# A change to a kernel

A Trainium2 kernel in raw Bass. Each change is traced through the code before it is run; then its result is given, and at the end why.

## The inputs

From the reference program:

~~~python
kernel_name = 'mk_xattn_seq_d2_seqx_r4_44d6f7'
~~~

The reference program's inputs, by name, type and shape:

~~~text
x: float32 [2, 512, 320]
ctx_768: float32 [2, 1024, 192]
L0_xattn_Wq: float32 [320, 320]
L0_xattn_Wk: float32 [192, 320]
L0_xattn_Wv: float32 [192, 320]
L0_xattn_Wq_ca: float32 [4, 320]
L0_xattn_Wk_ca: float32 [192, 320]
L0_xattn_Wv_ca: float32 [192, 320]
L0_xattn_Wout: float32 [320, 320]
L0_xattn_b_out: float32 [320]
L1_xattn_n1_g: float32 [320]
L1_xattn_n1_b: float32 [320]
L1_xattn_q1: float32 [320, 320]
L1_xattn_k1: float32 [320, 320]
L1_xattn_v1: float32 [320, 320]
L1_xattn_o1_w: float32 [320, 320]
L1_xattn_o1_b: float32 [320]
L1_xattn_n2_g: float32 [320]
L1_xattn_n2_b: float32 [320]
L1_xattn_q2: float32 [320, 320]
L1_xattn_k2: float32 [192, 320]
L1_xattn_v2: float32 [192, 320]
L1_xattn_o2_w: float32 [320, 320]
L1_xattn_o2_b: float32 [320]
L1_xattn_n3_g: float32 [320]
L1_xattn_n3_b: float32 [320]
L1_xattn_ff_w1: float32 [320, 2560]
L1_xattn_ff_b1: float32 [2560]
L1_xattn_ff_w2: float32 [1280, 320]
L1_xattn_ff_b2: float32 [320]
~~~

## The kernel

This version passes the check below.

~~~python
import numpy as np
import concourse.bass as bass
from concourse import mybir
F32 = mybir.dt.float32
F32R = mybir.dt.float32r
ALU = mybir.AluOpType
ACT = mybir.ActivationFunctionType
AX = mybir.AxisListType
B, SQ, D = 2, 512, 320
SK, DC = 1024, 192
TOK = B * SQ
TT = TOK // 128
FTILES = [(0, 128), (128, 128), (256, 64)]
KF = len(FTILES)
CT, CP = 2, 96
NCA = 4
UQ = DC
H0, D0 = 8, 40
H1, D1 = 20, 16
FF = 4 * D
FT = FF // 128
EPS = 1e-5
RING = 4
PRING = 4
SBANKS = (4, 5, 6)
SPREAD = {1: ((0, 3), (3, 4)), 2: ((0, 1), (1, 3), (3, 4))}
OBANK = 7
class Attention:
    def __init__(self, name, heads, d, width, terms_q, terms_k, nq, qt, keys, lead):
        self.name, self.heads, self.d = name, heads, d
        self.width = width
        self.g = 128 // width
        self.pairs = self.g // 2
        self.groups = B * heads // self.g
        self.terms_q, self.terms_k = terms_q, terms_k
        self.rows = max(96, d * len(terms_q))
        self.nq, self.qt, self.nqt = nq, qt, nq // qt
        self.keys = keys
        self.kt = -(-keys // 128)
        self.size = [min(128, keys - 128 * t) for t in range(self.kt)]
        self.chunks = [(c, min(512, keys - c)) for c in range(0, keys, 512)]
        self.items = [(j, q, c) for j in range(self.g) for q in range(self.nqt) for c in range(len(self.chunks))]
        self.per_step = len(self.items) // self.kt
        self.lead = lead
        self.cols = self.g * self.nqt
        self.scale = float(d) ** -0.5
        self.shift = 2
        self.loops = (self.groups - 2) // 3
        assert self.kt < lead < 2 * self.kt + 1 and len(self.items) % self.kt == 0
HH_L = (0, 0, 1)
H_LH = (0, 1, 0)
HHLL = (0, 0, 1, 1)
HLHL = (0, 1, 0, 1)
A_MAIN = Attention("main", H0, D0, 64, HH_L, H_LH, SQ, 128, SK - NCA, 13)
A_CA = Attention("ca", H0, D0, 64, HH_L, H_LH, UQ, 96, SQ, 6)
A_SELF = Attention("self", H1, D1, 32, HHLL, HLHL, SQ, 128, SQ, 7)
A_CROSS = Attention("cross", H1, D1, 32, HHLL, HLHL, SQ, 128, SK, 12)
class At:
    def __init__(self, loop, off):
        self.loop, self.off = loop, off
        self.slot = off % 3
    def plus(self, k):
        return At(self.loop, self.off + k)
    def times(self, per, k=0):
        return self.loop * (3 * per) + (self.off * per + k)
    def turn(self, per, k=0):
        return self.loop * per + ((self.off // 3 + 1) * per + k)
def build(nc, ins, out_dram):
    at = [16512]
    def place(name, shape, dt=F32, offset=None):
        size = int(np.prod(shape[1:])) * 4
        if offset is None:
            offset = at[0]
            at[0] += -(-size // 32) * 32
        return nc.alloc_sbuf_tensor_at(name, shape, dt, offset=offset)
    def region(size):
        start = at[0]
        at[0] += size
        return start
    ident = place("ident", [128, 128])
    params = place("params", [128, 38])
    brows = place("brows", [128, 4, D])
    onehot = place("onehot", [CP, 2, SQ])
    hmask = place("hmask", [128, KF, H0 * NCA])
    w_s0 = place("w_s0", [128, KF, D])
    w_s1 = place("w_s1", [128, KF, D])
    w_s2 = place("w_s2", [128, KF, D])
    w_pad_a = place("w_pad_a", [128, 5, D])
    w_pad_b = place("w_pad_b", [128, 5, D])
    act_t = place("act_t", [128, KF, TOK])
    resid = place("resid", [128, TT, D])
    r1 = region(max(16384 + 4 * 2560 + 2 * 2560, 20480 + 6144))
    ctx_t = place("ctx_t", [CP, CT, B * SK], offset=r1)
    w_k0 = place("w_k0", [CP, CT, D], offset=r1 + 16384)
    w_v0 = place("w_v0", [CP, CT, D], offset=r1 + 18944)
    w_k2 = place("w_k2", [CP, CT, D], offset=r1 + 21504)
    w_v2 = place("w_v2", [CP, CT, D], offset=r1 + 24064)
    w_kca = place("w_kca", [CP, CT, D], offset=r1 + 26624)
    w_vca = place("w_vca", [CP, CT, D], offset=r1 + 29184)
    out_t = place("out_t", [128, 10, SQ], offset=r1)
    ca_t = place("ca_t", [128, 8, UQ], offset=r1 + 20480)
    r2 = region(3 * 8192 + 3 * 16384 + 3 * 4096 + PRING * 4096)
    q_st = [place(f"q_st{s}", [128, 2048], F32R, offset=r2 + 8192 * s) for s in range(3)]
    k_st = [place(f"k_st{s}", [128, 4096], F32R, offset=r2 + 24576 + 16384 * s) for s in range(3)]
    v_st = [place(f"v_st{s}", [128, 8, 128], F32, offset=r2 + 73728 + 4096 * s) for s in range(3)]
    probs = place("probs", [128, PRING, 2, SQ], F32, offset=r2 + 86016)
    w_ff1 = place("w_ff1", [128, KF, 2 * FF], F32, offset=r2)
    w_ff2 = place("w_ff2", [128, FT, D], F32, offset=r2 + 30720)
    ff_t = place("ff_t", [128, FT, TOK], F32, offset=r2 + 43520)
    gelu = place("gelu", [128, 2, SQ], F32, offset=r2 + 84480)
    split = place("split", [128, RING, 2, SQ], F32R, offset=r2 + 86016)
    r4 = region(4096)
    vpad0 = place("vpad0", [128, 2, H0, 64], offset=r4)
    ep3 = place("ep3", [32, B, SQ], offset=r4)
    vpad1 = place("vpad1", [128, 2, H1, 32])
    maxp = place("maxp", [128, 3, 32])
    negm = place("negm", [128, 3, 16])
    msplit = place("msplit", [16, 3, 2, 128], F32R)
    r5 = region(2048)
    turned = place("turned", [128, SQ], offset=r5)
    back = place("back", [128, SQ])
    recip = place("recip", [128, 32])
    ca_nat = place("ca_nat", [NCA, B, DC], offset=r5)
    r6 = region(2560)
    xhat = place("xhat", [128, 2, D], offset=r6)
    wqca = place("wqca", [NCA, D], offset=r6)
    q2t = place("q2t", [128, KF, UQ], offset=r6)
    stats = place("stats", [128, 6])
    mv = place("mv", [128, TT, 2])
    rstd = place("rstd", [128, TT])
    std = place("std", [128, TT])
    eps = place("eps", [128, 1])
    kbd = place("kbd", [128, B, KF, H0, NCA])
    vbd = place("vbd", [128, B, KF, H0, NCA])
    vw = place("vw", [32, B, D], offset=r1 + 26624)
    p3 = place("p3", [CP, B, 2, 32], offset=r1 + 29184)
    s3 = place("s3", [CP, 2, 32], offset=r1 + 29696)
    assert at[0] <= 229344, at[0]
    PS = nc.alloc_psum_tensor("PS", [128, 8, 512], F32)
    def dram(name, shape):
        return nc.dram_tensor(name, shape, F32, kind="Internal").ap()
    q0_d, x0_d = dram("q0_d", [2, B * D, SQ]), dram("x0_d", [2, B * D, SQ])
    k0_d, cq_d = dram("k0_d", [2, B * D, SK]), dram("cq_d", [2, B * D, UQ])
    q1_d, k1_d = dram("q1_d", [2, B * D, SQ]), dram("k1_d", [2, B * D, SQ])
    q2_d, k2_d = dram("q2_d", [2, B * D, SQ]), dram("k2_d", [2, B * D, SK])
    v0_d, vx_d = dram("v0_d", [8, 128, 8, 128]), dram("vx_d", [8, 128, 4, 128])
    v1_d, v2_d = dram("v1_d", [10, 128, 4, 128]), dram("v2_d", [10, 128, 8, 128])
    count = [0]
    def sem(name):
        count[0] += 1
        return nc.alloc_semaphore(name)
    loads = {
        "a": [(act_t, "x_t"), (w_s0, "Wq")],
        "c": [(ctx_t, "ctx_t"), (w_k0, "Wk"), (wqca, "Wq_ca"), (ca_nat, "ca"), (w_v0, "Wv"), (resid, "x")],
        "b": [(w_k2, "k2"), (w_v2, "v2"), (w_kca, "Wk_ca"), (w_vca, "Wv_ca"), (w_s1, "Wout"),
              (hmask, "hmask"), (ident, "ident"), (onehot, "onehot"),
              (params, "params"), (w_pad_a, "Wout_g"), (w_pad_b, "Wq_g"), (w_s2, "v1")],
    }
    loaded_a, loaded_c, loaded_b = sem("loaded_a"), sem("loaded_c"), sem("loaded_b")
    ALL_A, ALL_C, ALL_B = 16 * len(loads["a"]), 16 * len(loads["c"]), 16 * (len(loads["b"]) + 1)
    def rows_of(dst, b, m, c, n):
        f0, fn = FTILES[m]
        return dst[:, b * D + f0:b * D + f0 + fn, c:c + n].rearrange("t f n -> f t n")
    def feat_job(w, parts, ktiles, src, m, b, c, n, dst):
        f0, fn = FTILES[m]
        return dict(kind="s", mm=[(w[0:p, k, f0:f0 + fn], src(k, p)) for k, p in zip(range(ktiles), parts)],
                    m=fn, n=n, src=None, dst=rows_of(dst, b, m, c, n))
    XP = [128, 128, 64]
    CPS = [CP, CP]
    def x_cols(b):
        return lambda k, p: act_t[0:p, k, b * SQ:(b + 1) * SQ]
    def c_cols(b, c):
        return lambda k, p: ctx_t[0:p, k, b * SK + c:b * SK + c + 512]
    def v_job(mm, layer, dst, b, t):
        return dict(kind="v", mm=mm, layer=layer, src=None,
                    dst=dst[b * (4 if layer == 0 else 5):(b + 1) * (4 if layer == 0 else 5), :, t, :]
                    .rearrange("g p c -> p g c"))
    C_FROM = 2 * B * KF
    B_FROM = C_FROM + B * (2 * KF + KF + 8 + 4)
    def first_jobs():
        jobs = []
        for b in range(B):
            jobs += [feat_job(w_s0, XP, KF, x_cols(b), m, b, 0, SQ, q0_d) for m in range(KF)]
            jobs += [dict(kind="s", mm=None, m=FTILES[m][1], n=SQ, src=x_cols(b)(m, FTILES[m][1]),
                          dst=rows_of(x0_d, b, m, 0, SQ)) for m in range(KF)]
        for b in range(B):
            for c in (0, 512):
                jobs += [feat_job(w_k0, CPS, CT, c_cols(b, c), m, b, c, 512, k0_d) for m in range(KF)]
            jobs += [dict(kind="s", mm=[(wqca[:, FTILES[m][0]:FTILES[m][0] + FTILES[m][1]], ca_nat[:, b, :])],
                          m=FTILES[m][1], n=UQ, src=None, dst=rows_of(cq_d, b, m, 0, UQ)) for m in range(KF)]
            for t in range(8):
                jobs.append(v_job([(ctx_t[0:CP, k, b * SK + t * 128:b * SK + t * 128 + 128], w_v0[0:CP, k, :])
                                   for k in range(CT)], 0, v0_d, b, t))
            for t in range(4):
                j = v_job(None, 0, vx_d, b, t)
                j["src"] = resid[:, b * 4 + t, :]
                jobs.append(j)
        for b in range(B):
            for c in (0, 512):
                jobs += [feat_job(w_k2, CPS, CT, c_cols(b, c), m, b, c, 512, k2_d) for m in range(KF)]
            for t in range(8):
                jobs.append(v_job([(ctx_t[0:CP, k, b * SK + t * 128:b * SK + t * 128 + 128], w_v2[0:CP, k, :])
                                   for k in range(CT)], 1, v2_d, b, t))
        return jobs
    def self_jobs():
        jobs = []
        for b in range(B):
            for m in range(KF):
                jobs.append(feat_job(w_s0, XP, KF, x_cols(b), m, b, 0, SQ, q1_d))
                jobs.append(feat_job(w_s1, XP, KF, x_cols(b), m, b, 0, SQ, k1_d))
            for t in range(4):
                jobs.append(v_job([(act_t[0:p, k, (b * 4 + t) * 128:(b * 4 + t + 1) * 128], w_s2[0:p, k, :])
                                   for k, p in enumerate(XP)], 1, v1_d, b, t))
        return jobs
    def cross_jobs():
        return [feat_job(w_s0, XP, KF, x_cols(b), m, b, 0, SQ, q2_d) for b in range(B) for m in range(KF)]
    class Projection:
        def __init__(self, name, jobs):
            self.jobs, ns, nv, nm = [], 0, 0, 0
            for at_, j in enumerate(jobs):
                j["at"] = at_
                if j["kind"] == "s":
                    j["i"], ns = ns, ns + 1
                    if j["mm"]:
                        nm += 1
                        j["mm_count"] = nm
                else:
                    j["i"], nv = nv, nv + 1
                    if j["mm"]:
                        nm += 1
                        j["mm_count"] = nm
                self.jobs.append(j)
            self.ns, self.nv = ns, nv
            self.product = sem(name + "_product")
            self.high = sem(name + "_high")
            self.low = sem(name + "_low")
            self.padded = sem(name + "_padded")
            self.stored = [sem(f"{name}_stored{s}") for s in range(RING)]
            self.vstored = [sem(f"{name}_vstored{s}") for s in range(2)]
        def wait_stored(self, eng):
            for s in range(RING):
                n = len(range(s, self.ns, RING))
                if n:
                    eng.wait_ge(self.stored[s], 16 * n)
            for s in range(2):
                n = len(range(s, self.nv, 2))
                if n:
                    eng.wait_ge(self.vstored[s], 16 * n)
    first = Projection("first", first_jobs())
    selfp = Projection("selfp", self_jobs())
    crossp = Projection("crossp", cross_jobs())
    def split_bank(j):
        return PS[0:j["m"], j["i"] % RING, 0:j["n"]]
    def value_bank(j):
        return PS[:, 4 + j["i"] % 2, 0:D]
    def inputs_in(eng, ph, j):
        if ph is first:
            if j["at"] == C_FROM:
                eng.wait_ge(loaded_c, ALL_C)
            if j["at"] == B_FROM:
                eng.wait_ge(loaded_b, ALL_B)
    def pe_projection(pe, ph):
        for j in ph.jobs:
            inputs_in(pe, ph, j)
            if not j["mm"]:
                continue
            if j["kind"] == "s":
                if j["i"] >= RING:
                    pe.wait_ge(ph.low, j["i"] - RING + 1)
                o = split_bank(j)
            else:
                if j["i"] >= 2:
                    pe.wait_ge(ph.padded, j["i"] - 2 + 1)
                o = value_bank(j)
            for k, (w, a) in enumerate(j["mm"]):
                mm = nc.tensor.matmul(o, w, a, start=(k == 0), stop=(k == len(j["mm"]) - 1))
            mm.then_inc(ph.product, 1)
    def act_projection(act, ph):
        for j in ph.jobs:
            inputs_in(act, ph, j)
            if j["mm"]:
                act.wait_ge(ph.product, j["mm_count"])
            i = j["i"]
            if j["kind"] == "s":
                if i >= RING:
                    act.wait_ge(ph.stored[i % RING], 16 * (i // RING))
                nc.scalar.copy(split[0:j["m"], i % RING, 0, 0:j["n"]],
                               split_bank(j) if j["mm"] else j["src"]).then_inc(ph.high, 1)
            else:
                if i >= 2:
                    act.wait_ge(ph.vstored[i % 2], 16 * (i // 2))
                s = value_bank(j) if j["mm"] else j["src"]
                if j["layer"] == 0:
                    v = s.rearrange("p (h d) -> p h d", d=D0)
                    nc.scalar.copy(vpad0[:, i % 2, :, 0:31], v[:, :, 0:31])
                    nc.scalar.copy(vpad0[:, i % 2, :, 32:41], v[:, :, 31:40]).then_inc(ph.padded, 1)
                else:
                    nc.scalar.copy(vpad1[:, i % 2, :, 0:D1],
                                   s.rearrange("p (h d) -> p h d", d=D1)).then_inc(ph.padded, 1)
    def dve_projection(dve, ph):
        for j in ph.jobs:
            if j["kind"] == "s":
                i = j["i"]
                dve.wait_ge(ph.high, i + 1)
                nc.vector.tensor_tensor(split[0:j["m"], i % RING, 1, 0:j["n"]],
                                        split_bank(j) if j["mm"] else j["src"],
                                        split[0:j["m"], i % RING, 0, 0:j["n"]].bitcast(F32),
                                        ALU.subtract).then_inc(ph.low, 1)
    def sp_projection(sp, ph):
        for j in ph.jobs:
            i = j["i"]
            if j["kind"] == "s":
                sp.wait_ge(ph.low, i + 1)
                sp.dma_start(j["dst"], split[0:j["m"], i % RING, :, 0:j["n"]].bitcast(F32)).then_inc(
                    ph.stored[i % RING], 16)
            else:
                sp.wait_ge(ph.padded, i + 1)
                pad = vpad0 if j["layer"] == 0 else vpad1
                sp.dma_start(j["dst"], pad[:, i % 2, :, :].rearrange("p h w -> p (h w)").rearrange(
                    "p (g c) -> p g c", c=128)).then_inc(ph.vstored[i % 2], 16)
    for a, (qd, kd, vd, dest) in ((A_MAIN, (q0_d, k0_d, v0_d, out_t)), (A_CA, (cq_d, x0_d, vx_d, ca_t)),
                                  (A_SELF, (q1_d, k1_d, v1_d, out_t)), (A_CROSS, (q2_d, k2_d, v2_d, out_t))):
        a.qd, a.kd, a.vd, a.dest = qd, kd, vd, dest
        n = a.name
        a.qk_loaded = [sem(f"{n}_qk_loaded{s}") for s in range(3)]
        a.v_loaded = [sem(f"{n}_v_loaded{s}") for s in range(3)]
        a.m_loaded = [sem(f"{n}_m_loaded{s}") for s in range(3)]
        a.score = sem(f"{n}_score")
        a.score_free = sem(f"{n}_score_free")
        a.neg_ready = sem(f"{n}_neg_ready")
        a.m_high = sem(f"{n}_m_high")
        a.pair = sem(f"{n}_pair")
        a.exp = sem(f"{n}_exp")
        a.used = sem(f"{n}_used")
        a.out_read = sem(f"{n}_out_read")
        a.norm = sem(f"{n}_norm")
        a.out_back = sem(f"{n}_out_back")
        a.out_done = sem(f"{n}_out_done")
    A_MAIN.ones, A_SELF.ones = sem("main_ones"), sem("self_ones")
    def q_view(a, s):
        return q_st[s][:, 0:a.g * a.nq].rearrange("p (j n) -> p j n", j=a.g)
    def k_view(a, s):
        kw = SK if a.keys > SQ else SQ
        return k_st[s][:, 0:a.g * kw].rearrange("p (j n) -> p j n", j=a.g)
    def item_index(a, g, i):
        if isinstance(g.loop, int) and g.loop * 3 + g.off == 0:
            return i, i % 3
        k = i - 1 + (1 if i >= a.per_step else 0)
        per = len(a.items) + 1
        return g.times(per, k), (g.off * per + k) % 3
    def flip_index(a, g):
        per = len(a.items) + 1
        last = isinstance(g.loop, int) and g.loop * 3 + g.off == a.groups - 1
        k = per - 1 + (0 if last else a.per_step)
        return g.times(per, k), (g.off * per + k) % 3
    def max_step(a, g, t):
        n = g.loop * 3 + g.off if isinstance(g.loop, int) else None
        ended = g.plus(-1) if t == 0 and n != 0 and (n is None or n <= a.groups) else None
        if n is not None and n >= a.groups:
            return (ended if n == a.groups else None), []
        return ended, [(i, a.items[i]) for i in range(t * a.per_step, (t + 1) * a.per_step)]
    def ahead(a, g, t):
        return g.plus((t + a.lead) // a.kt), (t + a.lead) % a.kt
    def run_groups(eng, a, body):
        with eng.Fori(0, a.loops) as r:
            for u in range(3):
                body(At(r, u))
        for n in range(3 * a.loops, a.groups):
            body(At(n // 3, n % 3))
    def sp_attention(sp, a, before, previous):
        before.wait_stored(sp)
        if a is A_MAIN:
            sp.wait_ge(a.ones, 1)
        if a is A_SELF:
            sp.wait_ge(a.ones, 2)
        kw = SK if a.keys > SQ else SQ
        rows = a.g * a.d
        def load_qk(g):
            r0 = g.times(rows)
            s = g.slot
            for t, part in enumerate(a.terms_q):
                sp.dma_start(q_view(a, s)[t * a.d:(t + 1) * a.d, :, :].bitcast(F32),
                             a.qd[part, bass.ds(r0, rows), 0:a.nq].rearrange("(j d) n -> d j n", j=a.g)).then_inc(
                    a.qk_loaded[s], 16)
            for t, part in enumerate(a.terms_k):
                sp.dma_start(k_view(a, s)[t * a.d:(t + 1) * a.d, :, :].bitcast(F32),
                             a.kd[part, bass.ds(r0, rows), 0:kw].rearrange("(j d) n -> d j n", j=a.g)).then_inc(
                    a.qk_loaded[s], 16)
        def load_v(g):
            n = g.times(1)
            sp.dma_start(v_st[g.slot][:, 0:a.kt, :],
                         a.vd[bass.ds(n, 1), :, 0:a.kt, :].rearrange("o p t c -> (o p) t c")).then_inc(
                a.v_loaded[g.slot], 16)
        def load_m(g):
            sp.wait_ge(a.score_free, 3 + flip_index(a, g)[0] + 1)
            for part in range(2):
                sp.dma_start(q_st[g.slot][a.rows + part:a.rows + part + 1, 0:a.g * a.nq].bitcast(F32).rearrange(
                    "o (c n) -> o c n", n=a.qt), msplit[0:a.cols, g.slot, part, 0:a.qt].bitcast(F32)).then_inc(
                    a.m_loaded[g.slot], 16)
        for n in range(3):
            if previous is not None:
                last = max(x for x in range(previous.groups) if x % 3 == n) + 1
                steps = previous.kt * previous.pairs
                sp.wait_ge(previous.pair, last * steps)
            load_qk(At(n // 3, n % 3))
            if previous is not None:
                sp.wait_ge(previous.used, PRING + last * steps)
            load_v(At(n // 3, n % 3))
        load_m(At(0, 0))
        def body(g):
            load_m(g.plus(1))
            sp.wait_ge(a.pair, g.times(a.kt * a.pairs, a.kt * a.pairs))
            load_qk(g.plus(3))
            sp.wait_ge(a.used, g.times(a.kt * a.pairs, PRING + a.kt * a.pairs))
            load_v(g.plus(3))
        loops = (a.groups - 3) // 3
        with sp.Fori(0, loops) as r:
            for u in range(3):
                body(At(r, u))
        for n in range(3 * loops, a.groups - 1):
            if n + 3 < a.groups:
                body(At(n // 3, n % 3))
            else:
                load_m(At((n + 1) // 3, (n + 1) % 3))
    def pe_attention(pe, a):
        steps = a.kt * a.pairs
        pe.sem_inc(a.used, PRING)
        def item(g, i, j, q, c):
            k, bank = item_index(a, g, i)
            if i == 0:
                pe.wait_ge(a.qk_loaded[g.slot], g.turn(16 * 2 * len(a.terms_q)))
            pe.wait_ge(a.score_free, k + 1)
            c0, cn = a.chunks[c]
            nc.tensor.matmul(PS[0:a.qt, SBANKS[bank], 0:cn],
                             q_view(a, g.slot)[0:a.rows, j, q * a.qt:(q + 1) * a.qt],
                             k_view(a, g.slot)[0:a.rows, j, c0:c0 + cn],
                             start=True, stop=True).then_inc(a.score, 1)
        def flip(ended):
            k, bank = flip_index(a, ended)
            pe.wait_ge(a.neg_ready, ended.times(1, 1))
            pe.wait_ge(a.score_free, k + 1)
            nc.tensor.transpose(PS[0:a.cols, SBANKS[bank], 0:a.qt],
                                negm[0:a.qt, ended.slot, 0:a.cols],
                                ident[0:a.qt, 0:a.qt]).then_inc(a.score, 1)
        def maxima(g, t, lo=0, hi=4):
            ended, items = max_step(a, g, t)
            n = len(items)
            for i, jqc in items[-(-lo * n // 4):-(-hi * n // 4)]:
                item(g, i, *jqc)
            if ended is not None and hi == 4:
                flip(ended)
        def scores(g, t, p):
            sz = a.size[t]
            if t == 0 and p == 0:
                pe.wait_ge(a.m_loaded[g.slot], g.turn(32))
            q = g.times(steps, t * a.pairs + p)
            bank = 2 * ((g.off * steps + t * a.pairs + p) % 2)
            pe.wait_ge(a.exp, q + 1)
            for half in range(2):
                j = 2 * p + half
                mm = nc.tensor.matmul(PS[0:sz, bank + half, 0:a.nq],
                                      k_view(a, g.slot)[0:a.rows + 2, j, t * 128:t * 128 + sz],
                                      q_view(a, g.slot)[0:a.rows + 2, j, :], start=True, stop=True)
            mm.then_inc(a.pair, 1)
        def values(g, t, p):
            sz, w = a.size[t], a.width
            if t == 0 and p == 0:
                pe.wait_ge(a.v_loaded[g.slot], g.turn(16))
                pe.wait_ge(a.out_read, g.times(1, 1))
            q = g.times(steps, t * a.pairs + p)
            slot = (g.off * steps + t * a.pairs + p) % PRING
            pe.wait_ge(a.exp, q + 3)
            for half in range(2):
                j = 2 * p + half
                mm = nc.tensor.matmul(PS[w * j:w * j + w, OBANK, 0:a.nq],
                                      v_st[g.slot][0:sz, t, w * j:w * j + w],
                                      probs[0:sz, slot, half, 0:a.nq],
                                      start=(t == 0), stop=(t == a.kt - 1), tile_position=(0, w * j))
            mm.then_inc(a.used, 1)
        for x in range(a.lead):
            maxima(At(x // a.kt // 3, x // a.kt % 3), x % a.kt)
        for p in range(a.pairs):
            scores(At(0, 0), 0, p)
        def body(g):
            last = isinstance(g.loop, int) and g.loop * 3 + g.off == a.groups - 1
            for t in range(a.kt):
                for p in range(a.pairs):
                    if t + 1 < a.kt:
                        scores(g, t + 1, p)
                    elif not last:
                        scores(g.plus(1), 0, p)
                    maxima(*ahead(a, g, t), *SPREAD[a.pairs][p])
                for p in range(a.pairs):
                    values(g, t, p)
                maxima(*ahead(a, g, t), *SPREAD[a.pairs][-1])
        run_groups(pe, a, body)
    def act_attention(act, a):
        act.sem_inc(a.exp, 2)
        def body(g):
            steps = a.kt * a.pairs
            for t in range(a.kt):
                for p in range(a.pairs):
                    x = g.off * steps + t * a.pairs + p
                    q = g.times(steps, t * a.pairs + p)
                    act.wait_ge(a.pair, q + 1)
                    act.wait_ge(a.used, q + 1)
                    nc.scalar.activation(probs[0:a.size[t], x % PRING, :, 0:a.nq],
                                         PS[0:a.size[t], 2 * (x % 2):2 * (x % 2) + 2, 0:a.nq],
                                         ACT.Exp, scale=a.scale).then_inc(a.exp, 1)
        run_groups(act, a, body)
    def dve_attention(dve, a):
        steps = a.kt * a.pairs
        nch = len(a.chunks)
        dve.sem_inc(a.score_free, 3)
        dve.sem_inc(a.out_read, 1)
        dve.sem_inc(a.out_back, 1)
        def maxima(g, t, normalising=None, done=0):
            ended, items = max_step(a, g, t)
            if ended is not None:
                k = item_index(a, ended, len(a.items) - 1)[0]
                dve.wait_ge(a.score_free, 3 + k + 1)
                nc.vector.tensor_reduce(negm[0:a.qt, ended.slot, 0:a.cols],
                                        maxp[0:a.qt, ended.slot, 0:a.cols * nch].rearrange("p (c k) -> p c k", k=nch),
                                        AX.X, ALU.max, negate=True).then_inc(a.neg_ready, 1)
            for n, (i, (j, q, c)) in enumerate(items):
                k, bank = item_index(a, g, i)
                dve.wait_ge(a.score, k + 1)
                nc.vector.tensor_reduce(maxp[0:a.qt, g.slot, i:i + 1], PS[0:a.qt, SBANKS[bank], 0:a.chunks[c][1]],
                                        AX.X, ALU.max).then_inc(a.score_free, 1)
                if normalising is not None:
                    normalise(normalising, done + n)
            if ended is not None:
                k, bank = flip_index(a, ended)
                dve.wait_ge(a.score, k + 1)
                src = PS[0:a.cols, SBANKS[bank], 0:a.qt]
                nc.vector.tensor_copy(msplit[0:a.cols, ended.slot, 0, 0:a.qt], src).then_inc(a.m_high, 1)
                dve.wait_ge(a.m_high, ended.times(1, 1))
                nc.vector.tensor_tensor(msplit[0:a.cols, ended.slot, 1, 0:a.qt], src,
                                        msplit[0:a.cols, ended.slot, 0, 0:a.qt].bitcast(F32),
                                        ALU.subtract).then_inc(a.score_free, 1)
            return done + len(items) if normalising is not None else 0
        def normalise(g, part):
            view = turned[:, 0:a.nq].rearrange("p (b r) -> p b r", r=32)
            if part == 0:
                dve.wait_ge(a.used, g.times(steps, PRING + steps))
                dve.wait_ge(a.out_back, g.times(1, 1))
                nc.vector.transpose(turned[:, 0:a.nq], PS[:, OBANK, 0:a.nq]).then_inc(a.out_read, 1)
            elif part == 1:
                dve.wait_ge(a.out_read, g.times(1, 2))
                nc.vector.reciprocal(recip[:, 0:a.nq // 32], view[:, :, 31]).then_inc(a.norm, 1)
            elif part == 2:
                dve.wait_ge(a.norm, g.times(2, 1))
                nc.vector.tensor_tensor(view, view, recip[:, 0:a.nq // 32].rearrange("p (b o) -> p b o", o=1)
                                        .to_broadcast([128, a.nq // 32, 32]), ALU.mult).then_inc(a.norm, 1)
            elif part == 3:
                dve.wait_ge(a.norm, g.times(2, 2))
                dve.wait_ge(a.out_done, g.times(1, 1))
                nc.vector.transpose(back[:, 0:a.nq], turned[:, 0:a.nq]).then_inc(a.out_back, 1)
        for x in range(a.lead + a.shift):
            maxima(At(x // a.kt // 3, x // a.kt % 3), x % a.kt)
        def body(g):
            done = 0
            for t in range(a.kt):
                if t < a.kt - a.shift:
                    maxima(*ahead(a, g, t + a.shift))
                else:
                    done = maxima(*ahead(a, g, t + a.shift), normalising=g, done=done)
            for part in range(done, 4):
                normalise(g, part)
        run_groups(dve, a, body)
    def pool_outputs(pool, a):
        pool.sem_inc(a.out_done, 1)
        def body(g):
            pool.wait_ge(a.out_back, g.times(1, 2))
            nc.gpsimd.tensor_copy(a.dest[:, bass.ds(g.times(1), 1), 0:a.nq],
                                  back[:, 0:a.nq].rearrange("p (o n) -> p o n", o=1)).then_inc(a.out_done, 1)
        run_groups(pool, a, body)
        pool.wait_ge(a.out_done, 1 + a.groups)
    def pool_rows(pool, a):
        filled = a.d * len(a.terms_q)
        for s in range(3):
            m = nc.gpsimd.memset(k_st[s][96:128, :].bitcast(F32), 1.0)
        m.then_inc(a.ones, 1)
        pool.wait_ge(a.ones, 1)
        if filled < 96:
            for s in range(3):
                nc.gpsimd.memset(k_st[s][filled:96, :].bitcast(F32), 0.0)
                m = nc.gpsimd.memset(q_st[s][filled:96, :].bitcast(F32), 0.0)
            m.then_inc(a.ones, 1)
            pool.wait_ge(a.ones, 2)
    ca_prod, ca_evac = sem("ca_prod"), sem("ca_evac")
    ca_chain = sem("ca_chain")
    ca_ready = sem("ca_ready")
    def pe_ca_weights(pe):
        pe.wait_ge(first.low, first.ns)
        pe.wait_ge(first.padded, first.nv)
        for b in range(B):
            for i, w in enumerate((w_kca, w_vca)):
                for m, (f0, fn) in enumerate(FTILES):
                    for k in range(CT):
                        c0 = b * SK + SK - NCA
                        mm = nc.tensor.matmul(PS[0:fn, 6 * 0 + 2 * b + i, 4 * m:4 * m + 4], w[0:CP, k, f0:f0 + fn],
                                              ctx_t[0:CP, k, c0:c0 + NCA], start=(k == 0), stop=(k == CT - 1))
                mm.then_inc(ca_prod, 1)
        pe.wait_ge(ca_evac, 4)
        for b in range(B):
            for m, (f0, fn) in enumerate(FTILES):
                mm = nc.tensor.matmul(PS[0:32, 4 + b, 0:D], vbd[0:fn, b, m, :, :].rearrange("p h t -> p (h t)"),
                                      w_s1[0:fn, m, :], start=(m == 0), stop=(m == KF - 1))
            mm.then_inc(ca_prod, 1)
    def dve_ca_weights(dve):
        for b in range(B):
            for i, dst in enumerate((kbd, vbd)):
                dve.wait_ge(ca_prod, 2 * b + i + 1)
                for m, (f0, fn) in enumerate(FTILES):
                    o = nc.vector.tensor_tensor(dst[0:fn, b, m, :, :],
                                                hmask[0:fn, m, :].rearrange("p (h t) -> p h t", t=NCA),
                                                PS[0:fn, 2 * b + i, 4 * m:4 * m + 4].rearrange(
                                                    "p (o t) -> p o t", o=1).to_broadcast([fn, H0, NCA]), ALU.mult)
                o.then_inc(ca_evac, 1)
        for b in range(B):
            dve.wait_ge(ca_prod, 4 + b + 1)
            nc.vector.tensor_copy(vw[:, b, :], PS[0:32, 4 + b, 0:D]).then_inc(ca_evac, 1)
    def pe_ca_tail(pe):
        for b in range(B):
            pe.wait_ge(A_CA.out_done, 1 + A_CA.groups)
            if b:
                pe.wait_ge(ca_ready, 5 * b)
            for m, (f0, fn) in enumerate(FTILES):
                for g in range(4):
                    mm = nc.tensor.matmul(PS[0:fn, m, 0:UQ], w_pad_b[:, g, f0:f0 + fn], ca_t[:, b * 4 + g, :],
                                          start=(g == 0), stop=(g == 3))
                mm.then_inc(ca_prod, 1)
            pe.wait_ge(ca_ready, 5 * b + 3)
            for h in range(2):
                for m, (f0, fn) in enumerate(FTILES):
                    mm = nc.tensor.matmul(PS[0:CP, 3, 32 * h:32 * h + 32], q2t[0:fn, m, 96 * h:96 * h + 96],
                                          kbd[0:fn, b, m, :, :].rearrange("p h t -> p (h t)"),
                                          start=(m == 0), stop=(m == KF - 1))
            mm.then_inc(ca_prod, 1)
            pe.wait_ge(ca_evac, 6 + 2 * b + 2)
            for h in range(2):
                mm = nc.tensor.matmul(PS[0:32, 4, 0:SQ], p3[:, b, h, :], onehot[:, h, :],
                                      start=(h == 0), stop=(h == 1))
            mm.then_inc(ca_prod, 1)
    def act_ca_tail(act):
        for b in range(B):
            for m, (f0, fn) in enumerate(FTILES):
                act.wait_ge(ca_prod, 6 + 5 * b + m + 1)
                nc.scalar.copy(q2t[0:fn, m, :], PS[0:fn, m, 0:UQ]).then_inc(ca_ready, 1)
            act.wait_ge(ca_evac, 6 + 2 * b + 1)
            nc.scalar.activation(p3[:, b, :, :], s3[:, :, :], ACT.Exp, scale=A_CA.scale).then_inc(ca_ready, 1)
            act.wait_ge(ca_prod, 6 + 5 * b + 5)
            nc.scalar.copy(ep3[:, b, :], PS[0:32, 4, 0:SQ]).then_inc(ca_ready, 1)
    def dve_ca_tail(dve):
        for b in range(B):
            dve.wait_ge(ca_prod, 6 + 5 * b + 4)
            view = "p h (g t) -> p (h g) t"
            s_in = PS[0:CP, 3, 0:64].rearrange("p (g t) -> p g t", t=NCA)
            m16 = recip[0:CP, 0:16]
            nc.vector.tensor_reduce(m16, s_in, AX.X, ALU.max).then_inc(ca_chain, 1)
            dve.wait_ge(ca_chain, 3 * b + 1)
            nc.vector.tensor_tensor(s3[:, :, :].rearrange(view, t=NCA), s_in,
                                    m16.rearrange("p (g o) -> p g o", o=1).to_broadcast([CP, 16, NCA]),
                                    ALU.subtract).then_inc(ca_evac, 1)
            dve.wait_ge(ca_ready, 5 * b + 4)
            e = p3[:, b, :, :].rearrange(view, t=NCA)
            nc.vector.tensor_reduce(recip[0:CP, 16:32], e, AX.X, ALU.add).then_inc(ca_chain, 1)
            dve.wait_ge(ca_chain, 3 * b + 2)
            nc.vector.reciprocal(recip[0:CP, 0:16], recip[0:CP, 16:32]).then_inc(ca_chain, 1)
            dve.wait_ge(ca_chain, 3 * b + 3)
            nc.vector.tensor_tensor(e, e, recip[0:CP, 0:16].rearrange("p (g o) -> p g o", o=1)
                                    .to_broadcast([CP, 16, NCA]), ALU.mult).then_inc(ca_evac, 1)
    class Join:
        def __init__(self, name, groups, w, bias, norm, ca):
            self.name, self.groups, self.w, self.bias, self.norm, self.ca = name, groups, w, bias, norm, ca
            self.biased = sem(name + "_biased")
            self.product = sem(name + "_product")
            self.added = sem(name + "_added")
            self.chain = sem(name + "_chain")
            self.root = sem(name + "_root")
            self.normed = sem(name + "_normed")
            self.flipped = sem(name + "_flipped")
            self.ready = sem(name + "_ready")
    join0 = Join("join0", 4, w_pad_a, 0, 0, True)
    join1 = Join("join1", 5, w_pad_b, 1, 1, False)
    join2 = Join("join2", 5, w_pad_a, 2, 2, False)
    def pool_bias(pool, jn):
        for t in range(TT):
            o = nc.gpsimd.tensor_tensor(resid[:, t, :], resid[:, t, :], brows[:, jn.bias, :], ALU.add)
        o.then_inc(jn.biased, 1)
    def pe_join(pe, jn, a):
        pe.wait_ge(a.out_done, 1 + a.groups)
        if jn.ca:
            pe.wait_ge(ca_ready, 10)
        def product(t):
            b, c = t // 4, (t % 4) * 128
            if t >= 4:
                pe.wait_ge(jn.added, t - 3)
            for g in range(jn.groups):
                mm = nc.tensor.matmul(PS[:, t % 4, 0:D], out_t[:, b * jn.groups + g, c:c + 128], jn.w[:, g, :],
                                      start=(g == 0), stop=(g == jn.groups - 1 and not jn.ca))
            if jn.ca:
                mm = nc.tensor.matmul(PS[:, t % 4, 0:D], ep3[:, b, c:c + 128], vw[:, b, :], start=False, stop=True)
            mm.then_inc(jn.product, 1)
        def flip(t):
            pe.wait_ge(jn.normed, t + 1)
            if t >= 4:
                pe.wait_ge(jn.ready, t - 3)
            for m, (f0, fn) in enumerate(FTILES):
                mm = nc.tensor.transpose(PS[0:fn, 4 + t % 4, 128 * m:128 * m + 128], xhat[:, t % 2, f0:f0 + fn],
                                         ident[:, :])
            mm.then_inc(jn.flipped, 1)
        for t in range(TT + 2):
            if t < TT:
                product(t)
            if t >= 2:
                flip(t - 2)
    def dve_join(dve, jn):
        dve.wait_ge(jn.biased, 1)
        for t in range(TT):
            dve.wait_ge(jn.product, t + 1)
            nc.vector.tensor_tensor(resid[:, t, :], PS[:, t % 4, 0:D], resid[:, t, :], ALU.add).then_inc(jn.added, 1)
            dve.wait_ge(jn.added, t + 1)
            nc.vector.bn_stats(stats[:, :], resid[:, t, :]).then_inc(jn.chain, 1)
            dve.wait_ge(jn.chain, 3 * t + 1)
            nc.vector.bn_aggr(mv[:, t, :], stats[:, :]).then_inc(jn.chain, 1)
            dve.wait_ge(jn.chain, 3 * t + 2)
            dve.wait_ge(jn.root, t + 1)
            nc.vector.reciprocal(rstd[:, t:t + 1], std[:, t:t + 1]).then_inc(jn.chain, 1)
            dve.wait_ge(jn.chain, 3 * t + 3)
            if t >= 2:
                dve.wait_ge(jn.flipped, t - 1)
            nc.vector.tensor_scalar(xhat[:, t % 2, :], resid[:, t, :], mv[:, t, 0:1], rstd[:, t:t + 1],
                                    ALU.subtract, ALU.mult).then_inc(jn.normed, 1)
    def act_join(act, jn):
        def flipped(t):
            act.wait_ge(jn.flipped, t + 1)
            for m, (f0, fn) in enumerate(FTILES):
                c = 6 * jn.norm + m
                o = nc.scalar.activation(act_t[0:fn, m, t * 128:(t + 1) * 128],
                                         PS[0:fn, 4 + t % 4, 128 * m:128 * m + 128], ACT.Identity,
                                         bias=params[0:fn, c + 3:c + 4], scale=params[0:fn, c:c + 1])
            o.then_inc(jn.ready, 1)
        for t in range(TT + 1):
            if t < TT:
                act.wait_ge(jn.chain, 3 * t + 2)
                nc.scalar.activation(std[:, t:t + 1], mv[:, t, 1:2], ACT.Sqrt, bias=eps[:, :]).then_inc(jn.root, 1)
            if t:
                flipped(t - 1)
    ff_loaded, ff_product, ff_gelu, ff_inner = sem("ff_loaded"), sem("ff_product"), sem("ff_gelu"), sem("ff_inner")
    ff_biased, ff_down, ff_out, out_stored = sem("ff_biased"), sem("ff_down"), sem("ff_out"), sem("out_stored")
    def pe_ff(pe):
        pe.wait_ge(join2.ready, TT)
        pe.wait_ge(ff_loaded, 32)
        for half in range(B):
            for m in range(FT):
                i = half * FT + m
                if i >= 2:
                    pe.wait_ge(ff_inner, i - 1)
                for part in range(2):
                    f0 = part * FF + m * 128
                    for k, p in enumerate(XP):
                        mm = nc.tensor.matmul(PS[:, 2 * (i % 2) + part, :], w_ff1[0:p, k, f0:f0 + 128],
                                              act_t[0:p, k, half * SQ:(half + 1) * SQ], start=(k == 0), stop=(k == 2))
                mm.then_inc(ff_product, 1)
        for t in range(TT):
            pe.wait_ge(ff_inner, FT * (t // 4 + 1))
            if t >= 4:
                pe.wait_ge(ff_out, t - 3)
            for m in range(FT):
                mm = nc.tensor.matmul(PS[:, 4 + t % 4, 0:D], ff_t[:, m, t * 128:(t + 1) * 128], w_ff2[:, m, :],
                                      start=(m == 0), stop=(m == FT - 1))
            mm.then_inc(ff_down, 1)
    def act_ff(act):
        for i in range(B * FT):
            act.wait_ge(ff_product, i + 1)
            if i >= 2:
                act.wait_ge(ff_inner, i - 1)
            c = 18 + FT + i % FT
            nc.scalar.activation(gelu[:, i % 2, :], PS[:, 2 * (i % 2) + 1, :], ACT.Gelu,
                                 bias=params[:, c:c + 1]).then_inc(ff_gelu, 1)
    def dve_ff(dve):
        for i in range(B * FT):
            m, half = i % FT, i // FT
            dve.wait_ge(ff_gelu, i + 1)
            nc.vector.scalar_tensor_tensor(out=ff_t[:, m, half * SQ:(half + 1) * SQ], in0=PS[:, 2 * (i % 2), :],
                                           scalar=params[:, 18 + m:19 + m], in1=gelu[:, i % 2, :],
                                           op0=ALU.add, op1=ALU.mult).then_inc(ff_inner, 1)
        dve.wait_ge(ff_biased, 1)
        for t in range(TT):
            dve.wait_ge(ff_down, t + 1)
            nc.vector.tensor_tensor(resid[:, t, :], PS[:, 4 + t % 4, 0:D], resid[:, t, :], ALU.add).then_inc(ff_out, 1)
    pads_zero, pads_set = sem("pads_zero"), sem("pads_set")
    block = nc.Block()
    with block:
        @block.sync
        def _(sp):
            for dst, name in loads["a"]:
                sp.dma_start(dst[:], ins[name]).then_inc(loaded_a, 16)
            for dst, name in loads["c"]:
                sp.dma_start(dst[:], ins[name]).then_inc(loaded_c, 16)
            for dst, name in loads["b"]:
                sp.dma_start(dst[:], ins[name]).then_inc(loaded_b, 16)
            sp.dma_start(brows[:].rearrange("p a d -> p (a d)"), ins["brows"].partition_broadcast(128)).then_inc(loaded_b, 16)
            sp_projection(sp, first)
            sp_attention(sp, A_MAIN, first, None)
            sp.wait_ge(ca_evac, 6)
            for dst, name in ((w_s0, "q1"), (w_s1, "k1")):
                sp.dma_start(dst[:], ins[name]).then_inc(loaded_b, 16)
            sp_attention(sp, A_CA, first, A_MAIN)
            sp.wait_ge(ca_prod, 6 + 10)
            sp.dma_start(w_pad_b[:], ins["o1_g"]).then_inc(loaded_b, 16)
            sp.wait_ge(join0.product, TT)
            sp.dma_start(w_pad_a[:], ins["o2_g"]).then_inc(loaded_b, 16)
            sp_projection(sp, selfp)
            sp.wait_ge(selfp.padded, selfp.nv)
            sp.dma_start(w_s0[:], ins["q2"]).then_inc(loaded_b, 16)
            sp_attention(sp, A_SELF, selfp, A_CA)
            sp_projection(sp, crossp)
            sp_attention(sp, A_CROSS, crossp, A_SELF)
            sp.wait_ge(A_CROSS.out_done, 1 + A_CROSS.groups)
            sp.dma_start(w_ff1[:], ins["ff_w1"]).then_inc(ff_loaded, 16)
            sp.dma_start(w_ff2[:], ins["ff_w2"]).then_inc(ff_loaded, 16)
            for t in range(TT):
                sp.wait_ge(ff_out, t + 1)
                sp.dma_start(out_dram[t * 128:(t + 1) * 128, :], resid[:, t, :]).then_inc(out_stored, 16)
            sp.wait_ge(out_stored, 16 * TT)
        @block.tensor
        def _(pe):
            pe.wait_ge(loaded_a, ALL_A)
            pe_projection(pe, first)
            pe_ca_weights(pe)
            pe.wait_ge(ca_evac, 6)
            pe_attention(pe, A_MAIN)
            pe.wait_ge(A_MAIN.out_read, 1 + A_MAIN.groups)
            pe_attention(pe, A_CA)
            pe_ca_tail(pe)
            pe_join(pe, join0, A_MAIN)
            pe.wait_ge(loaded_b, ALL_B + 16 * 4)
            pe.wait_ge(join0.ready, TT)
            pe_projection(pe, selfp)
            pe.wait_ge(selfp.low, selfp.ns)
            pe.wait_ge(selfp.padded, selfp.nv)
            pe_attention(pe, A_SELF)
            pe_join(pe, join1, A_SELF)
            pe.wait_ge(loaded_b, ALL_B + 16 * 5)
            pe.wait_ge(join1.ready, TT)
            pe_projection(pe, crossp)
            pe.wait_ge(crossp.low, crossp.ns)
            pe_attention(pe, A_CROSS)
            pe_join(pe, join2, A_CROSS)
            pe_ff(pe)
        @block.scalar
        def _(act):
            act.wait_ge(loaded_a, ALL_A)
            act.wait_ge(pads_set, 1)
            act_projection(act, first)
            act.wait_ge(loaded_b, ALL_B)
            act_attention(act, A_MAIN)
            act_attention(act, A_CA)
            act_ca_tail(act)
            act_join(act, join0)
            act_projection(act, selfp)
            act_attention(act, A_SELF)
            act_join(act, join1)
            act_projection(act, crossp)
            act_attention(act, A_CROSS)
            act_join(act, join2)
            act_ff(act)
        @block.vector
        def _(dve):
            dve.wait_ge(loaded_a, ALL_A)
            dve_projection(dve, first)
            dve.wait_ge(loaded_b, ALL_B)
            dve_ca_weights(dve)
            dve_attention(dve, A_MAIN)
            dve_attention(dve, A_CA)
            dve_ca_tail(dve)
            dve_join(dve, join0)
            dve_projection(dve, selfp)
            dve_attention(dve, A_SELF)
            dve_join(dve, join1)
            dve_projection(dve, crossp)
            dve_attention(dve, A_CROSS)
            dve_join(dve, join2)
            dve_ff(dve)
        @block.gpsimd
        def _(pool):
            nc.gpsimd.memset(eps[:], EPS)
            nc.gpsimd.memset(vpad0[:], 0.0)
            nc.gpsimd.memset(vpad1[:], 0.0).then_inc(pads_zero, 1)
            pool.wait_ge(pads_zero, 1)
            nc.gpsimd.memset(vpad0[:, :, :, 31:32], 1.0)
            nc.gpsimd.memset(vpad0[:, :, :, 63:64], 1.0)
            nc.gpsimd.memset(vpad1[:, :, :, 31:32], 1.0).then_inc(pads_set, 1)
            pool.wait_ge(pads_set, 1)
            pool_rows(pool, A_MAIN)
            pool.wait_ge(first.padded, first.nv)
            pool.wait_ge(loaded_b, ALL_B)
            pool_bias(pool, join0)
            pool_outputs(pool, A_MAIN)
            pool_outputs(pool, A_CA)
            pool.wait_ge(A_CA.pair, A_CA.groups * A_CA.kt * A_CA.pairs)
            pool_rows(pool, A_SELF)
            pool.wait_ge(join0.normed, TT)
            pool_bias(pool, join1)
            pool_outputs(pool, A_SELF)
            pool.wait_ge(join1.normed, TT)
            pool_bias(pool, join2)
            pool_outputs(pool, A_CROSS)
            pool.wait_ge(join2.normed, TT)
            for t in range(TT):
                o = nc.gpsimd.tensor_tensor(resid[:, t, :], resid[:, t, :], brows[:, 3, :], ALU.add)
            o.then_inc(ff_biased, 1)
def kernel(**inputs):
    import numpy as _np
    import concourse.bacc as _bacc
    from concourse import mybir as _mybir
    from concourse.bass_utils import run_bass_kernel_spmd as _run
    i = {k: _np.asarray(v) for k, v in inputs.items()}
    def tiles(a, p=128):
        n = -(-a.shape[0] // p)
        full = _np.zeros((n * p, a.shape[1]), a.dtype)
        full[:a.shape[0]] = a
        return full.reshape(n, p, a.shape[1]).transpose(1, 0, 2)
    def by_group(w, heads, d, width):
        g = 128 // width
        full = _np.zeros((heads // g, 128, w.shape[1]), w.dtype)
        for h in range(heads):
            r = width * (h % g)
            full[h // g, r:r + min(d, 31)] = w[h * d:h * d + min(d, 31)]
            if d > 31:
                full[h // g, r + 32:r + 32 + d - 31] = w[h * d + 31:(h + 1) * d]
        if heads // g < 5:
            full = _np.concatenate([full, _np.zeros((5 - heads // g, 128, w.shape[1]), w.dtype)])
        return full.transpose(1, 0, 2)
    x = i["x"].reshape(TOK, D)
    ctx = i["ctx_768"].reshape(B * SK, DC)
    L0, L1 = "L0_xattn_", "L1_xattn_"
    f32 = x.dtype
    one = _np.zeros((UQ, SQ), f32)
    one[_np.linspace(0, DC - 1, SQ).astype(_np.int64), _np.arange(SQ)] = 1.0
    mask = _np.zeros((D, H0, NCA), f32)
    for h in range(H0):
        mask[h * D0:(h + 1) * D0, h] = 1.0
    cols = [tiles(i[L1 + n][:, None])[:, :, 0] for n in ("n1_g", "n1_b", "n2_g", "n2_b", "n3_g", "n3_b", "ff_b1")]
    feed = {
        "x_t": tiles(x.T), "x": tiles(x), "ctx_t": tiles(ctx.T, CP),
        "ca": i["ctx_768"][:, SK - NCA:].transpose(1, 0, 2),
        "Wq": tiles(i[L0 + "Wq"]), "Wout": tiles(i[L0 + "Wout"]),
        "Wk": tiles(i[L0 + "Wk"], CP), "Wv": tiles(i[L0 + "Wv"], CP),
        "Wk_ca": tiles(i[L0 + "Wk_ca"], CP), "Wv_ca": tiles(i[L0 + "Wv_ca"], CP), "Wq_ca": i[L0 + "Wq_ca"],
        "Wq_g": by_group(i[L0 + "Wq"], H0, D0, 64), "Wout_g": by_group(i[L0 + "Wout"], H0, D0, 64),
        "q1": tiles(i[L1 + "q1"]), "k1": tiles(i[L1 + "k1"]), "v1": tiles(i[L1 + "v1"]), "q2": tiles(i[L1 + "q2"]),
        "k2": tiles(i[L1 + "k2"], CP), "v2": tiles(i[L1 + "v2"], CP),
        "o1_g": by_group(i[L1 + "o1_w"], H1, D1, 32), "o2_g": by_group(i[L1 + "o2_w"], H1, D1, 32),
        "ff_w1": tiles(i[L1 + "ff_w1"]), "ff_w2": tiles(i[L1 + "ff_w2"]),
        "params": _np.concatenate(cols, axis=1),
        "brows": _np.concatenate([i[L0 + "b_out"], i[L1 + "o1_b"], i[L1 + "o2_b"], i[L1 + "ff_b2"]]),
        "onehot": tiles(one, CP), "hmask": tiles(mask.reshape(D, H0 * NCA)), "ident": _np.eye(128, dtype=f32),
    }
    nc = _bacc.Bacc("TRN2", target_bir_lowering=False, num_devices=1)
    arrays, args = {}, {}
    for name, a in feed.items():
        a = _np.ascontiguousarray(a)
        arrays[f"in_{name}"] = a
        args[name] = nc.dram_tensor(f"in_{name}", a.shape, _mybir.dt.from_np(a.dtype), kind="ExternalInput").ap()
    out = nc.dram_tensor("out_0", (TOK, D), _mybir.dt.float32, kind="ExternalOutput").ap()
    build(nc, args, out)
    r = _run(nc, [arrays], core_ids=[0])
    return r.results[0]["out_0"].reshape(B, SQ, D)
~~~

## The check

Each version is built for the chip and then run in the instruction-level simulator with its race detector on. The run must end, and the outputs must be finite and agree with the reference within bounds. A version can fail by a data race, a semaphore race, a deadlock, NaN or inf, wrong values, a read of memory that it has not written, or a refusal by the build. The simulator fills memory that was never written with NaN and refuses most reads of bytes that still belong to an earlier tile.

## Change 1, to the kernel above

~~~diff
--- before.py
+++ after.py
@@ -44,15 +44,16 @@
         self.lead = lead
         self.cols = self.g * self.nqt
         self.scale = float(d) ** -0.5
-        self.shift = 2
-        self.loops = (self.groups - 2) // 3
+        self.shift = 1
+        span = (lead + self.shift + self.kt - 1) // self.kt
+        self.loops = (self.groups - span) // 3
         assert self.kt < lead < 2 * self.kt + 1 and len(self.items) % self.kt == 0
 HH_L = (0, 0, 1)
 H_LH = (0, 1, 0)
 HHLL = (0, 0, 1, 1)
 HLHL = (0, 1, 0, 1)
 A_MAIN = Attention("main", H0, D0, 64, HH_L, H_LH, SQ, 128, SK - NCA, 13)
-A_CA = Attention("ca", H0, D0, 64, HH_L, H_LH, UQ, 96, SQ, 6)
+A_CA = Attention("ca", H0, D0, 64, HH_L, H_LH, UQ, 96, SQ, 8)
 A_SELF = Attention("self", H1, D1, 32, HHLL, HLHL, SQ, 128, SQ, 7)
 A_CROSS = Attention("cross", H1, D1, 32, HHLL, HLHL, SQ, 128, SK, 12)
 class At:
@@ -444,10 +445,10 @@
                                 ident[0:a.qt, 0:a.qt]).then_inc(a.score, 1)
         def maxima(g, t, lo=0, hi=4):
             ended, items = max_step(a, g, t)
-            n = len(items)
-            for i, jqc in items[-(-lo * n // 4):-(-hi * n // 4)]:
+            start, stop = -(-lo * len(items) // 4), -(-hi * len(items) // 4)
+            for i, jqc in items[start:stop]:
                 item(g, i, *jqc)
-            if ended is not None and hi == 4:
+            if ended is not None and (hi == 4 if items else lo == 0):
                 flip(ended)
         def scores(g, t, p):
             sz = a.size[t]
@@ -563,8 +564,13 @@
             for t in range(a.kt):
                 if t < a.kt - a.shift:
                     maxima(*ahead(a, g, t + a.shift))
+                elif a.per_step > 1:
+                    done = maxima(*ahead(a, g, t + a.shift), normalising=g, done=done)
                 else:
-                    done = maxima(*ahead(a, g, t + a.shift), normalising=g, done=done)
+                    normalise(g, done)
+                    maxima(*ahead(a, g, t + a.shift))
+                    normalise(g, done + 1)
+                    done += 2
             for part in range(done, 4):
                 normalise(g, part)
         run_groups(dve, a, body)
~~~

### Trace

**Step 1. The diff, hunk by hunk.**
- `Attention.__init__`: `shift` goes from 2 to 1 for all four attentions. `loops` becomes `(groups - span) // 3`.
- `A_CA`: `lead` goes from 6 to 8.
- PE `maxima`: same slice bounds. The flip condition becomes `hi == 4 if items else lo == 0`. Touches `SBANKS`, `score`, `neg_ready`, `score_free`.
- DVE `body`: a new branch for `per_step == 1` puts part 0 of `normalise` before `maxima` and part 1 after it. Touches `turned`, `recip`, `OBANK`, `out_read`, `norm`.

**Step 2. Constants.**
- MAIN: groups 8, kt 8, per_step 2, span (13+1+7)//8 = 2, loops 2 (before: 2).
- CA: groups 8, kt 4, 4 items, per_step 1, span (8+1+3)//4 = 3, loops 1 (before: 2).
- SELF: groups 10, kt 4, per_step 4, span 11//4 = 2, loops 2.
- CROSS: groups 10, kt 8, per_step 4, span 20//8 = 2, loops 2.

The assert `a.kt < lead < 2 * a.kt + 1` gives 4 < 8 < 9 for CA, so it holds. Only CA reaches the new `else`.

**Step 3. Can a symbolic group run past the end?** With a register loop, `max_step` has n None and always emits items. CA covers groups 0..2 in the loop. DVE looks at `ahead(g, t + 1)` = g + (t+9)//4, at most g+3 = 5 < 8. MAIN's last looped step on DVE is 8·5+7+14 = 61, group 7. SELF: 4·5+3+8 = 31, group 7. CROSS: 8·5+7+13 = 60, group 7. All exist. A symbolic ended group is at most 6, so missing the `last` case in `flip_index` costs nothing. Unrolled groups reach n = 8, 9, 10 for CA. Then n == 8 at t = 0 returns ended = 7 with no items, and n > 8 returns None.

**Step 4. Do CA's indices still match issue order?** Group 0 gives k = 0..3. Group 1 item 0 gives 5−1 = 4, flip of 0 gives 0+4+1 = 5, and item 1 gives 5+0+1 = 6. Group 7 item 3 gives 35+3 = 38, and its flip gives 35+4 = 39. PE issues the item before the flip in each t = 0 step, so order and index agree. Banks use `% 3` on per = 5. Moving three groups shifts by 15, so loop and unrolled forms agree.

**Step 5. Is each flip issued exactly once?** For pairs = 1 the calls are (0,3) and (3,4). With one item, (0,3) takes items[0:1] and (3,4) takes items[1:1]. There `items` is still the full nonempty list, so the flip is at `hi == 4`, once. With no items it is at `lo == 0`, once. For pairs = 2 the calls (0,1), (1,3), (3,4) give once either way. The prologue call (0,4) satisfies both forms.

**Step 6. CA start: is there a cycle?** The PE prologue covers steps 0..7, groups 0 and 1, with flip 0 in step 4. DVE's prologue covers 0..8, and step 8 is group 2, t = 0, with flip 1. PE issues step 8 in body(0), t = 0: `scores(0,1)`, item, `values(0,0)`, flip 1. `values` needs `out_read` ≥ 1, given by DVE's opening `sem_inc`, and `exp` ≥ 3, which is `scores(0,0)` through ACT. That needs `m_loaded` for group 0, which needs flip 0, handled in DVE's prologue. SP's `load_m(1)` needs flip 1 and feeds `scores(1,0)` in body(0), t = 3. No cycle.

**Step 7. CA middle trip: does the new branch block?** DVE body(g), t = 3 first runs `normalise(g, 0)`, needing all `used` of group g. `values(g,3)` follows PE's item of step 4g+11, which DVE took at its t = 2. So `used` arrives and `out_read` reaches g+2. DVE's `maxima` then handles group g+3, t = 0, with flip g+2. PE reaches that in body(g+1), t = 0: item, `values(g+1,0)` waiting `out_read` ≥ g+2, then the flip. Because part 0 is already done, `values` passes and the flip follows. Had part 0 come after the whole `maxima`, DVE would wait for the flip and PE for `out_read`; `normalise(g, done)` ahead of `maxima` closes this. PE's item also needs q and k of g+3. SP issues `load_qk(g+3)` after `pair` of group g, complete in body(g), t = 2.

**Step 8. CA end.** DVE body(5), t = 3 handles group 8: `normalise(5,0)`, then neg of 7 after k = 38 (`score_free` 42), then the wait for flip 39. PE issues that flip in body(6), t = 0, in the first call. It needs `score_free` ≥ 40, already met. `load_m(7)` then serves `scores(7,0)` in body(6), t = 3. Bodies 6 and 7 on DVE have no work in `maxima`, so parts 0, 1, then 2, 3 run: `done += 2` leaves `range(2, 4)`.

**Step 9. The other attentions with shift 1.** MAIN body(g), t = 7 takes group g+2, t = 5, which PE issues in body(g+1), t = 0, both items in call (0,3), before `values(g+1,0)`. DVE does one item, then part 0, so `values` proceeds. SELF takes group g+2, t = 3. Item 0 is issued in call (0,1) before `values`, and item 3 only after it; DVE runs part 0 right after item 0, so nothing waits in a ring. CROSS takes group g+2, t = 4, likewise. None of these steps has t = 0, so no flip sits inside. The late flips are at MAIN step 64 (PE body 6, t = 3), SELF 40 (body 8, t = 1) and CROSS 80 (body 8, t = 4). Each precedes `scores` of the final group, at t = kt−1 of that body.

**Step 10. Does the longer CA lead overwrite a slot still in use?** There are three slots, with groups g, g+1 and g+2 live during body(g).
- `load_qk(g+3)` waits for all `pair` of g. Matmuls complete in program order, as the Trainium skill's TensorE page states, so the earlier item reads of slot g are done.
- `maxp` of g+3 is written at step (g+3, 0). The neg read of g finished before flip g, whose `score` DVE awaited.
- `msplit` of g+3 is written after flip g+3 in PE body(g+2). PE passed `m_loaded` of g in body(g−1), so that DMA has landed.
- `load_m(g+1)` writes the rows that `scores(g-2)` read. Its flip is in PE body(g), after those scores, and `score_free` carries the order.

**Step 11. DVE hazards in the new order.** Part 0 writes `turned`, then `maxima` writes `maxp`, `negm` and `msplit` only, then part 1 waits `out_read` ≥ g+2 before `recip`. Parts 2 and 3 keep their `norm` waits. PE's rewrite of `OBANK` waits `out_read`, and banks 4 to 6 wait `score_free`, so two engines never share a bank unordered. No new operand or engine appears.

**Step 12. Weighing.** No fault was found. The riskiest place is CA's step (g+3, 0), where DVE awaits a flip that PE issues behind `values(g+1,0)`. It is closed by `normalise(g, done)` before `maxima`. The forecast is a pass; what risk remains is a missed ordering in the unrolled tail.

Verdict before the run: it passes the check (chance of passing: 88 in 100).

### Result

The version passed the check.

## Why change 1 passed

A near version deadlocked:

~~~text
DeadlockException: Deadlock detected!
simulate(): machine quiescent with 6 timeline(s) still parked — deadlock:
  The program has branches, so an instruction said to be still to come may never run.
  Core 0: DVE is stuck at I-7199 (TensorCopy, kernel.py:536): ca_score (Sem162) is 40 and must be >= 41. Everything found on this core that adds to it has run; PE I-2088 (Matmult, kernel.py:442) is the last in program order.
  Core 0: ACT is stuck at I-5582 (EventSemaphore, just before kernel.py:507): ca_pair (Sem166) is 30 and must be >= 31. PE I-2123 (Matmult, kernel.py:461) would add 1, but comes 4 instructions after I-2118, where PE is stuck; 1 more instruction would add to it.
[cut]
~~~

From that version to this one:

~~~diff
--- before.py
+++ after.py
@@ -45,6 +45,7 @@
         self.cols = self.g * self.nqt
         self.scale = float(d) ** -0.5
-        self.shift = 2
-        self.loops = (self.groups - 2) // 3
+        self.shift = 1
+        span = (lead + self.shift + self.kt - 1) // self.kt
+        self.loops = (self.groups - span) // 3
         assert self.kt < lead < 2 * self.kt + 1 and len(self.items) % self.kt == 0
 HH_L = (0, 0, 1)
@@ -564,6 +565,11 @@
                 if t < a.kt - a.shift:
                     maxima(*ahead(a, g, t + a.shift))
+                elif a.per_step > 1:
+                    done = maxima(*ahead(a, g, t + a.shift), normalising=g, done=done)
                 else:
-                    done = maxima(*ahead(a, g, t + a.shift), normalising=g, done=done)
+                    normalise(g, done)
+                    maxima(*ahead(a, g, t + a.shift))
+                    normalise(g, done + 1)
+                    done += 2
             for part in range(done, 4):
                 normalise(g, part)
~~~

CA is the risky attention: `lead` 8 makes DVE work on group g+3 during `body(g)`. With a register loop, `max_step` has `n` None, so it emits items even for a group that does not exist; the bound on `self.loops` alone prevents that. Here `span` is (8+1+3)//4 = 3, `self.loops` is (8−3)//3 = 1, the loop covers groups 0..2 and looks at most at group 5. Groups 3..7 are unrolled, and there `n >= a.groups` returns no items.

The near version kept `(self.groups - 2) // 3` = 2, so its loop ran to group 5. With shift 2, `body(5)`, t = 2 is step 20+2+10 = 32: group 8, t = 0. DVE took PE's 40th score, the flip of group 7, as an item. `flip_index` in loop form then gave k = 7·5+5 = 40, a wait for 41, while PE makes 32 items + 8 flips = 40. That is the message's "ca_score (Sem162) is 40 and must be >= 41".

ACT's wait for pair 31 follows: PE likely stands in `values(7, 0)`, whose `out_read` needs group 6's `normalise`. The deciding rule comes from the code. Before the change, `lead` 6 protected the same bound: 20+3+8 = 31, group 7.

On a chip. No chip run of this version is shown, and a pass in the simulator leaves that open.

The trace in hindsight. The forecast was right. Step 3 decided it: "at most g+3 = 5 < 8", with loops 1 from step 2. Step 8 completes it, as group 8 is reached only in unrolled form and group 7's flip is k = 39. Step 12 named the flip behind `values(g+1,0)` as the riskiest place; `normalise(g, done)` does precede it, but the old branch also ran part 0 after the single item and before the flip, so by the code that reordering was not what the near version lacked (the old branch with the new `span`: not run). The result settles the doubt about the unrolled tail in the simulator.

To carry over. When a lookahead grows in a loop that drops its end-of-range tests for register indices, recompute the last looped group plus the lookahead for each engine against the group count, and count the increments against the last wait.
